# A change to a kernel

A Trainium2 kernel in Tile for eight cores. Each change is traced through the code before it is run; then its result is given, and at the end why.

## The inputs

From the reference program:

~~~python
kernel_name = 'mk_sandwich_d1_jaxref_r4_3a0c24'
~~~

The reference program's inputs, by name, type and shape, before any split over the cores:

~~~text
L0_attn_x: bfloat16 [16, 1024, 256]
L0_attn_Wq: bfloat16 [256, 256]
L0_attn_Wk: bfloat16 [256, 256]
L0_attn_Wv: bfloat16 [256, 256]
L0_attn_Wo: bfloat16 [256, 256]
L0_attn_lambda_q1: bfloat16 [8]
L0_attn_lambda_k1: bfloat16 [8]
L0_attn_lambda_q2: bfloat16 [8]
L0_attn_lambda_k2: bfloat16 [8]
L0_attn_subln_g: bfloat16 [16]
L0_ffn_gate_w: bfloat16 [32, 256]
L0_ffn_gate_b: bfloat16 [32]
L0_ffn_w1: bfloat16 [32, 257, 1024]
L0_ffn_w2: bfloat16 [32, 1025, 256]
~~~

## The kernel

This version passes the check below.

~~~python
import math
import ml_dtypes
import numpy as np
import concourse.bass as bass
import concourse.tile as tile
from concourse import mybir
from concourse.kernels.custom_comms.mesh import tile_mesh_einops_device
from concourse.libnrt import PhysicalAddress
from concourse.replica_groups import get_dma_mask_from_physical, logical_to_physical_core_id
BF = mybir.dt.bfloat16
F32 = mybir.dt.float32
F16 = mybir.dt.float16
I16 = mybir.dt.int16
ACT = mybir.ActivationFunctionType
ALU = mybir.AluOpType
AX = mybir.AxisListType
GROUPS = [list(range(8))]
S = 1024
NT = 8
D = 256
LAMBDA_INIT = 0.8 - 0.6 * math.exp(-0.3 * 12)
EPS = 1e-5
SC = 128.0 * math.log2(math.e)
EXP_BIAS = float(round(127 * 128 - 128 * math.log2(1.5 * 1.0009)))
DVE_STEPS = (1, 6, 9, 14)
FREQ = np.array([1.0, 10.0, 100.0, float.fromhex("0x1.f40002p+9")], np.float32)
SAFE = 60.0
def input_shard_spec():
    ax = ("core_a", "core_b", "hbm")
    return {
        "L0_attn_x": (ax, None, None),
        "L0_ffn_w1": (ax, None, None),
        "L0_ffn_w2": (ax, None, None),
    }
def rope_tables():
    p = np.arange(128)
    col = np.arange(S)
    tok = (col % 128) * 8 + col // 128
    ang = (tok.astype(np.float32)[None, :] * FREQ[(p % 8) // 2][:, None]).astype(np.float32)
    ang = ang.astype(np.float64)
    return np.cos(ang).astype(np.float16), np.sin(ang).astype(np.float16)
def kernel(tc: tile.TileContext, ins: dict, outs: list) -> None:
    from contextlib import ExitStack
    with ExitStack() as ctx:
        _kernel(ctx, tc, ins, outs)
def _kernel(ctx, tc, ins, outs):
    nc = tc.nc
    V, A, G, PE = nc.vector, nc.scalar, nc.gpsimd, nc.tensor
    x_in = ins["L0_attn_x"]
    w1_in, w2_in = ins["L0_ffn_w1"], ins["L0_ffn_w2"]
    out = outs[0]
    const = ctx.enter_context(tc.sbuf_pool(name="const", bufs=1))
    pb = ctx.enter_context(tc.sbuf_pool(name="pb", bufs=2))
    pp = ctx.enter_context(tc.sbuf_pool(name="pp", bufs=11))
    wk = ctx.enter_context(tc.sbuf_pool(name="wk", bufs=2))
    ps_sc = ctx.enter_context(tc.psum_pool(name="ps_sc", bufs=3))
    ps_acc = ctx.enter_context(tc.psum_pool(name="ps_acc", bufs=1))
    ps_m = ctx.enter_context(tc.psum_pool(name="ps_m", bufs=1))
    def inline(arr, name):
        return nc.inline_tensor(np.ascontiguousarray(arr), name=name)
    xs = [pb.tile([128, NT, D], BF, name="xt") for _ in range(2)]
    xv = [x_in[b, :, :].rearrange("(p t) d -> p t d", p=128) for b in range(2)]
    for h in range(4):
        nc.sync.dma_start(out=xs[0][:, 2 * h : 2 * h + 2], in_=xv[0][:, 2 * h : 2 * h + 2])
    wq = {}
    ident = const.tile([128, 128], BF, name="ident")
    for nm in ("Wk", "Wq", "Wv", "Wo"):
        w = const.tile([128, 2, D], BF, name="w_" + nm)
        nc.scalar.dma_start(out=w[:], in_=ins["L0_attn_" + nm][:, :].rearrange("(k p) n -> p k n", p=128))
        wq[nm] = w
        if nm == "Wk":
            nc.scalar.dma_start(out=ident[:], in_=inline(np.eye(128).astype(ml_dtypes.bfloat16), "c_ident")[:, :])
    cos_np, sin_np = rope_tables()
    cosT = const.tile([128, S], F16, name="cosT")
    sinT = const.tile([128, S], F16, name="sinT")
    nc.sync.dma_start(out=cosT[:], in_=inline(cos_np, "c_cos")[:, :])
    nc.sync.dma_start(out=sinT[:], in_=inline(sin_np, "c_sin")[:, :])
    p_ = np.arange(128)
    misc_np = np.zeros((128, 8), np.float32)
    for j in range(4):
        misc_np[:, j] = np.where((p_ % 32) // 8 == j, SC / math.sqrt(8.0), 0.0)
    cmisc = const.tile([128, 8], F32, name="cmisc")
    nc.sync.dma_start(out=cmisc[:], in_=inline(misc_np, "c_misc")[:, :])
    oneh_np = np.zeros((4, 4, 32), np.float32)
    for a in range(4):
        oneh_np[a, a, :] = 1.0
    oneh = const.tile([4, 4, 32], BF, name="oneh")
    nc.sync.dma_start(out=oneh[:], in_=inline(oneh_np.astype(ml_dtypes.bfloat16), "c_oneh")[:, :, :])
    blk = const.tile([128, 16], BF, name="blk")
    blk_np = (p_[:, None] // 8 == np.arange(16)[None, :]).astype(ml_dtypes.bfloat16)
    nc.sync.dma_start(out=blk[:], in_=inline(blk_np, "c_blk")[:, :])
    mhalf = const.tile([128, 16], F32, name="mhalf")
    V.memset(mhalf[:], -0.5)
    lamv = const.tile([128, 4, 8], BF, name="lamv")
    for i, nm in enumerate(("lambda_q1", "lambda_k1", "lambda_q2", "lambda_k2")):
        nc.sync.dma_start(out=lamv[:, i, :], in_=ins["L0_attn_" + nm][:].partition_broadcast(128))
    gsub = const.tile([128, 1], BF, name="gsub")
    for r in range(8):
        nc.gpsimd.dma_start(out=gsub[16 * r : 16 * r + 16, :], in_=ins["L0_attn_subln_g"][:].unsqueeze(1))
    gw = const.tile([32, D], BF, name="gw")
    nc.sync.dma_start(out=gw[:], in_=ins["L0_ffn_gate_w"][:, :])
    gb = const.tile([32, 1], BF, name="gb")
    nc.sync.dma_start(out=gb[:], in_=ins["L0_ffn_gate_b"][:].unsqueeze(1))
    gbf = const.tile([32, 1], F32, name="gbf")
    V.tensor_copy(gbf[:], gb[:])
    w1s = const.tile([128, 4, 2, 1024], BF, name="w1s")
    w2s = const.tile([128, 4, 8, D], BF, name="w2s")
    b1s = const.tile([4, 1024], BF, name="b1s")
    b2s = const.tile([4, D], BF, name="b2s")
    def load_ffn(after):
        for a in range(4):
            V.tensor_copy(w1s[0:1, a, 0, 0:1], after)
            V.tensor_copy(w2s[0:1, a, 0, 0:1], after)
            nc.sync.dma_start(out=w1s[:, a], in_=w1_in[a, 0:256, :].rearrange("(k p) h -> p k h", p=128))
            nc.sync.dma_start(out=w2s[:, a], in_=w2_in[a, 0:1024, :].rearrange("(k p) h -> p k h", p=128))
        nc.sync.dma_start(out=b1s[:], in_=w1_in[:, 256, :])
        nc.sync.dma_start(out=b2s[:], in_=w2_in[:, 1024, :])
    wr = {}
    for nm in ("Wq", "Wk"):
        w = const.tile([128, 2, D], BF, name="wr_" + nm)
        V.tensor_scalar_mul(w[:, :, 0::2], wq[nm][:, :, 1::2], -1.0)
        V.tensor_copy(w[:, :, 1::2], wq[nm][:, :, 0::2])
        wr[nm] = w
    st_ = {"wide": True, "now": 0}
    def mt(shape, dtype, name):
        if st_["wide"]:
            return ps_sc.tile(shape, dtype, name=name, tag="sc")
        return ps_m.tile(shape, dtype, name=name, tag="m")
    late = {}
    def setup_late():
        gs = const.tile([128, 1], F32, name="gs")
        V.tensor_scalar_mul(gs[:], gsub[:], 1.0 - LAMBDA_INIT)
        wo = const.tile([128, 2, D], BF, name="wo")
        V.tensor_scalar_mul(wo[:], wq["Wo"][:], gs[:])
        lp = const.tile([128, 2, 8], F32, name="lp")
        V.tensor_tensor(lp[:], lamv[:, 0::2, :], lamv[:, 1::2, :], ALU.mult)
        ls = const.tile([128, 2], F32, name="ls")
        V.tensor_reduce(ls[:], lp[:], AX.X, ALU.add)
        le = const.tile([128, 2], F32, name="le")
        A.activation(le[:], ls[:], ACT.Exp)
        nlam = const.tile([128, 1], F32, name="nlam")
        V.tensor_tensor(nlam[:], le[:, 1:2], le[:, 0:1], ALU.subtract)
        V.tensor_scalar_add(nlam[:], nlam[:], -LAMBDA_INIT)
        gwT = const.tile([128, 2, 32], BF, name="gwT")
        gp = mt([128, 2, 32], BF, "gp")
        for k in range(2):
            PE.transpose(gp[:, k, :], gw[:, 128 * k : 128 * k + 128], ident[:32, :32])
        V.tensor_copy(gwT[:], gp[:])
        late.update(wo=wo, nlam=nlam, gwT=gwT)
    def rstd_of(mv, n):
        ve = wk.tile([128, NT], F32, name="ve", bufs=4)
        G.tensor_scalar(ve[:, :n], mv[:, :, 1], EPS, None, ALU.add)
        rs = wk.tile([128, NT], F32, name="rs", bufs=4)
        G.tensor_tensor(rs[:, :n], ve[:, :n], mhalf[:, :n], ALU.pow)
        return rs
    def ln_stats(src, n):
        mv = wk.tile([128, NT, 2], F32, name="mv", bufs=4)
        for t in range(n):
            st = wk.tile([128, 6], F32, name="st", bufs=4)
            V.bn_stats(st[:], src(t))
            V.bn_aggr(mv[:, t, :], st[:])
        return mv[:, :n, :], rstd_of(mv[:, :n, :], n)
    class Batch:
        pass
    HOLD, EVAC, WAIT = -1, -2, -3
    def par(*gens):
        live = [[g, 0] for g in gens]
        while live:
            if st_["wide"]:
                live.append(live.pop(0))
            it = next((it for it in live if it[1] <= st_["now"]), None)
            if it:
                try:
                    n = next(it[0]) or 1
                    while n < 0 and not st_["wide"]:
                        yield n
                        n = next(it[0]) or 1
                    it[1] = st_["now"] + max(n, 1) - 1
                except StopIteration:
                    live.remove(it)
                    continue
            yield
    def prep_ln(B, b):
        xt = xs[b]
        B.xn = pb.tile([128, NT, D], BF, name="xn", tag="xn", bufs=1)
        for h in range(4):
            mv, rs = ln_stats(lambda t: xt[:, 2 * h + t, :], 2)
            yield 2
            for t in range(2):
                eng = G if t and st_["wide"] else V
                eng.tensor_scalar(
                    B.xn[:, 2 * h + t, :], xt[:, 2 * h + t, :], mv[:, t, 0:1], rs[:, t : t + 1], ALU.subtract, ALU.mult
                )
            yield
    def load_x1():
        V.tensor_copy(xs[1][0:1, 0, 0:1], Bs[0].kT[0:1, 0, 0:1])
        nc.sync.dma_start(out=xs[1][:], in_=xv[1])
        yield 4
    def prep_xT(B):
        B.xT = pb.tile([128, 2, S], BF, name="xT", bufs=1)
        for t2 in range(4):
            tp = mt([128, 2, 2, 128], BF, "tp")
            for k in range(2):
                for t in range(2):
                    PE.transpose(tp[:, k, t, :], B.xn[:, 2 * t2 + t, 128 * k : 128 * k + 128], ident[:])
            yield EVAC
            V.tensor_copy(B.xT[:, :, 256 * t2 : 256 * t2 + 256], tp[:].rearrange("p k t c -> p k (t c)"))
            yield
    def prep_qk(B, c):
        if c == 0:
            B.kT = pb.tile([128, 2, S], BF, name="kT")
            B.qm = []
            B.big = pb.tile([128, 2, 2, 4], F32, name="big")
            G.memset(B.big[:], 0.0)
        wide = st_["wide"]
        qc = pb.tile([128, 4, S], BF, name="qm", bufs=4)
        B.qm.append(qc)
        n = 512 if wide else 256
        order = [(nm, h) for nm in ("Wk", "Wq") for h in range(S // n)]
        if wide:
            order = [("Wk", 0), ("Wq", 0), ("Wk", 1), ("Wq", 1)]
        add = V if wide else G
        for nm, h in order:
            sl = slice(n * h, n * h + n)
            ts = []
            pa = mt([128, 2, n], F32, "pa")
            for z, w in ((0, wq[nm]), (1, wr[nm])):
                for k in range(2):
                    PE.matmul(pa[:, z, :], w[:, k, 128 * c : 128 * c + 128], B.xT[:, k, sl], start=(k == 0), stop=(k == 1))
                if z == 0:
                    yield HOLD
            yield EVAC
            for z, tab in ((0, cosT), (1, sinT)):
                t1 = wk.tile([128, n], F32, name="t1", bufs=3)
                V.tensor_tensor(t1[:], pa[:, z, :], tab[:, sl], ALU.mult)
                ts.append(t1)
            if nm == "Wk":
                add.tensor_tensor(B.kT[:, c, sl], ts[0][:], ts[1][:], ALU.add)
            else:
                qT = wk.tile([128, n], BF, name="qT", bufs=2)
                yield
                V.tensor_tensor(qT[:], ts[0][:], ts[1][:], ALU.add)
                V.tensor_reduce(B.big[:, c, 1, h : h + 1], qT[:], AX.X, ALU.max, apply_absolute_value=True)
                for j in range(4):
                    V.tensor_scalar_mul(qc[:, j, sl], qT[:], cmisc[:, j : j + 1])
            yield
    def guard(B):
        for c in range(2):
            V.tensor_reduce(B.big[:, c, 0, 0:1], B.kT[:, c, :], AX.X, ALU.max, apply_absolute_value=True)
            yield
        red = wk.tile([128, 2, 2], F32, name="red", bufs=1)
        V.tensor_reduce(red[:], B.big[:], AX.X, ALU.max)
        pr = wk.tile([128, 2, 128], BF, name="pr", bufs=1)
        for c in range(2):
            V.tensor_tensor(
                pr[:, c, :],
                red[:, c, 0:1].broadcast_to([128, 128]),
                red[:, c, 1:2].broadcast_to([128, 128]),
                ALU.mult,
            )
        yield 2
        pg = mt([128, 2, 16], F32, "pg")
        for c in range(2):
            PE.matmul(pg[:, c, :], pr[:, c, :], blk[:], start=True, stop=True)
        yield EVAC
        mx = wk.tile([128, 1], F32, name="mx", bufs=1)
        V.tensor_reduce(mx[:], pg[:].rearrange("p c g -> p (c g)"), AX.X, ALU.max)
        V.tensor_scalar(mx[:], mx[:], SAFE * math.sqrt(8.0), None, ALU.is_le)
        B.unsafe = pb.tile([128, 1], mybir.dt.int32, name="unsafe")
        V.tensor_scalar(B.unsafe[:], mx[:], 0.5, None, ALU.is_lt)
        yield
    def fallback():
        for B, tag in zip(Bs, ("xn", "xT")):
            B.slow = pb.tile([128, NT, D], BF, name="slow" + tag, tag=tag, bufs=1)
            G.memset(B.slow[:], 0.0)
        either = wk.tile([1, 1], mybir.dt.int32, name="either", bufs=1)
        V.tensor_tensor(either[:], Bs[0].unsafe[0:1, :], Bs[1].unsafe[0:1, :], ALU.max)
        yield 4
        reg = nc.values_load(either[0:1, 0:1], min_val=0, max_val=1)
        yield 2
        with tc.If(reg > 0):
            for B in Bs:
                attention_with_max(B)
        yield
    def attention_with_max(B):
        with tc.For_i(0, 2, 1) as jj:
            with tc.For_i(0, NT, 1) as t:
                for c in range(2):
                    qd = wk.tile([128, 2, 128], BF, name="qd", bufs=1)
                    for jl in range(2):
                        V.tensor_copy(qd[:, jl : jl + 1, :], B.qm[c][:, bass.ds(2 * jj + jl, 1), bass.ds(128 * t, 128)])
                    for i in range(4):
                        vd = wk.tile([128, NT, 17], BF, name="vd", bufs=1)
                        V.tensor_copy(vd[:], B.va[:, :, bass.ds(17 * (8 * c + 2 * i) + 17 * jj, 17)])
                        oo = wk.tile([128, 2, 17], F32, name="oo", bufs=1)
                        for jl in range(2):
                            s = ps_sc.tile([128, 2, 512], F32, name="s", tag="sc")
                            for x in range(2):
                                PE.matmul(
                                    s[:, x, :],
                                    qd[32 * i : 32 * i + 32, jl, :],
                                    B.kT[32 * i : 32 * i + 32, c, 512 * x : 512 * x + 512],
                                    start=True,
                                    stop=True,
                                )
                            nm = wk.tile([128, 1], F32, name="nmx", bufs=1)
                            V.tensor_reduce(nm[:], s[:], AX.XY, ALU.max)
                            V.tensor_scalar_mul(nm[:], nm[:], -1.0 / SC)
                            Ps = wk.tile([128, 2, 512], I16, name="Ps", tag="ex_m", bufs=1)
                            A.activation(Ps[:].bitcast(BF), s[:], ACT.Exp, bias=nm[:], scale=1.0 / SC)
                            Pf = Ps[:].bitcast(BF).rearrange("p a b -> p (a b)")
                            tp = mt([128, NT, 128], BF, "tps")
                            for kt in range(NT):
                                PE.transpose(tp[:, kt, :], Pf[:, 128 * kt : 128 * kt + 128], ident[:])
                            PT = wk.tile([128, 2, 512], I16, name="PT", tag="ex_e", bufs=1)
                            Tf = PT[:].bitcast(BF).rearrange("p a b -> p (a b)")
                            V.tensor_copy(Tf, tp[:].rearrange("p k q -> p (k q)"))
                            po = ps_sc.tile([128, 17], F32, name="pos", tag="sc")
                            for kt in range(NT):
                                PE.matmul(po[:], Tf[:, 128 * kt : 128 * kt + 128], vd[:, kt, :], start=(kt == 0), stop=(kt == NT - 1))
                            V.tensor_copy(oo[:, jl, :], po[:])
                        rc = wk.tile([128, 2], F32, name="rcs", bufs=1)
                        V.reciprocal(rc[:].unsqueeze(2), oo[:, :, 16:17])
                        V.tensor_scalar_mul(rc[:, 1:2], rc[:, 1:2], late["nlam"][:])
                        for jl in range(2):
                            V.tensor_scalar_mul(oo[:, jl, 0:16], oo[:, jl, 0:16], rc[:, jl : jl + 1])
                        V.tensor_tensor(oo[:, 0, 0:16], oo[:, 0, 0:16], oo[:, 1, 0:16], ALU.add)
                        V.tensor_tensor(oo[:, 1, 0:16], oo[:, 0, 0:16], oo[:, 0, 0:16], ALU.mult)
                        ss = wk.tile([128, 1], F32, name="sss", bufs=1)
                        V.tensor_reduce(ss[:], oo[:, 1, 0:16], AX.X, ALU.add)
                        G.tensor_scalar(ss[:], ss[:], 1.0 / 16.0, EPS, ALU.mult, ALU.add)
                        G.tensor_tensor(ss[:], ss[:], mhalf[:, 0:1], ALU.pow)
                        V.tensor_scalar_mul(
                            B.slow[:, bass.ds(t, 1), bass.ds(16 * jj + 16 * (8 * c + 2 * i), 16)],
                            oo[:, 0:1, 0:16],
                            ss[:],
                        )
    def prep_v(B):
        B.va = pb.tile([128, NT, 288], BF, name="va")
        vh = B.va[:, :, 0:272].rearrange("p t (h e) -> p t h e", e=17)
        eng = V if st_["wide"] else G
        eng.memset(vh[:, :, :, 16:17], 1.0)
        eng.memset(B.va[:, :, 272:288], 0.0)
        for t in range(NT):
            pv = mt([128, D], F32, "pv")
            for k in range(2):
                PE.matmul(pv[:], B.xT[:, k, 128 * t : 128 * t + 128], wq["Wv"][:, k, :], start=(k == 0), stop=(k == 1))
            yield EVAC
            V.tensor_copy(vh[:, t, :, 0:16], pv[:].rearrange("p (h e) -> p h e", e=16))
            yield
    def normalise(B, hf, c, jj, oTs):
        T = mt([128, 2, 4, 128], BF, "T")
        for jl in range(2):
            for t in range(4):
                PE.transpose(T[:, jl, t, :], oTs[jl][:, 128 * t : 128 * t + 128], ident[:])
            if jl == 0:
                yield HOLD
        yield EVAC
        Tv = T[:].rearrange("p j t (i e) -> p (j t i) e", i=4)
        rc = wk.tile([128, 32], F32, name="rc")
        V.reciprocal(rc[:].unsqueeze(2), Tv[:, :, 16:17])
        V.tensor_scalar_mul(rc[:, 16:32], rc[:, 16:32], late["nlam"][:])
        o = wk.tile([128, 32, 16], F32, name="o", tag="o")
        V.tensor_tensor(o[:], Tv[:, :, 0:16], rc[:].unsqueeze(2).broadcast_to([128, 32, 16]), ALU.mult)
        a = wk.tile([128, 16, 16], F32, name="a")
        G.tensor_tensor(a[:], o[:, 0:16, :], o[:, 16:32, :], ALU.add)
        sq = o[:, 0:16, :]
        G.tensor_tensor(sq, a[:], a[:], ALU.mult)
        yield 3
        ss = wk.tile([128, 16], F32, name="ss")
        V.tensor_reduce(ss[:], sq, AX.X, ALU.add)
        G.tensor_scalar(ss[:], ss[:], 1.0 / 16.0, EPS, ALU.mult, ALU.add)
        rm = wk.tile([128, 16], F32, name="rm")
        G.tensor_tensor(rm[:], ss[:], mhalf[:], ALU.pow)
        G.tensor_tensor(
            B.anv[:, 4 * hf : 4 * hf + 4, c, :, jj, :],
            a[:].rearrange("p (t i) e -> p t i e", t=4),
            rm[:].rearrange("p (t i) -> p t i", t=4).unsqueeze(3).broadcast_to([128, 4, 4, 16]),
            ALU.mult,
        )
        yield
    def post_alloc(B):
        B.x1 = pb.tile([128, NT, D], F32, name="x1", bufs=1)
        B.xg = pb.tile([128, NT, D], BF, name="xg", bufs=1)
        B.lgs = pb.tile([32, S], F32, name="lgs", bufs=1)
        B.W = pb.tile([32, S], BF, name="W", bufs=1)
    def post(B, b, hf):
        while bk.urgent:
            yield WAIT
        I32 = mybir.dt.int32
        V.copy_predicated(
            B.an[:, 4 * hf : 4 * hf + 4, :].rearrange("p t d -> p (t d)").bitcast(I32),
            B.unsafe[:].broadcast_to([128, 2 * D]),
            B.slow[:, 4 * hf : 4 * hf + 4, :].rearrange("p t d -> p (t d)").bitcast(I32),
        )
        if hf == 0:
            post_alloc(B)
        yield from par(*[post_pair(B, b, 4 * hf + 2 * t2) for t2 in range(2)])
    def normal(dst, src, mv, rs):
        if not st_["wide"]:
            for t in range(2):
                V.tensor_scalar(dst[:, t, :], src[:, t, :], mv[:, t, 0:1], rs[:, t : t + 1], ALU.subtract, ALU.mult)
            return
        nmr = wk.tile([128, 2], F32, name="nmr", bufs=4)
        V.scalar_tensor_tensor(nmr[:], mv[:, :, 0], -1.0, rs[:, :2], ALU.mult, ALU.mult)
        for t in range(2):
            A.activation(dst[:, t, :], src[:, t, :], ACT.Identity, scale=rs[:, t : t + 1], bias=nmr[:, t : t + 1])
    def norm_add(po, dst, other, tmp=None):
        tmp = dst if tmp is None else tmp
        if st_["wide"]:
            mv, rs = ln_stats(lambda t: po[:, t, :], 2)
            yield
            normal(tmp, po, mv, rs)
            yield
            V.tensor_tensor(dst, tmp, other, ALU.add)
        else:
            V.tensor_copy(tmp, po[:])
            mv, rs = ln_stats(lambda t: tmp[:, t, :], 2)
            yield 3
            normal(tmp, tmp, mv, rs)
            G.tensor_tensor(dst, tmp, other, ALU.add)
    def post_pair(B, b, t0):
        tp = mt([128, 2, 2, 128], BF, "tpa")
        for k in range(2):
            for t in range(2):
                PE.transpose(tp[:, k, t, :], B.an[:, t0 + t, 128 * k : 128 * k + 128], ident[:])
        aT = wk.tile([128, 2, 2, 128], BF, name="aT")
        yield EVAC
        V.tensor_copy(aT[:], tp[:])
        yield
        po = mt([128, 2, D], F32, "po")
        for t in range(2):
            for k in range(2):
                PE.matmul(po[:, t, :], aT[:, k, t, :], late["wo"][:, k, :], start=(k == 0), stop=(k == 1))
            if t == 0:
                yield HOLD
        x1 = B.x1[:, t0 : t0 + 2, :]
        yield EVAC
        yield from norm_add(po, x1, xs[b][:, t0 : t0 + 2, :])
        yield 3
        mv, rs = ln_stats(lambda t: x1[:, t, :], 2)
        yield 3
        normal(B.xg[:, t0 : t0 + 2, :], x1, mv, rs)
        yield 2
        tg = mt([128, 2, 2, 128], BF, "tpg")
        for k in range(2):
            for t in range(2):
                PE.transpose(tg[:, k, t, :], B.xg[:, t0 + t, 128 * k : 128 * k + 128], ident[:])
        gT = wk.tile([128, 2, 256], BF, name="gT")
        yield EVAC
        V.tensor_copy(gT[:], tg[:].rearrange("p k t c -> p k (t c)"))
        yield
        pl = mt([32, 256], F32, "pl")
        for k in range(2):
            PE.matmul(pl[:], late["gwT"][:, k, :], gT[:, k, :], start=(k == 0), stop=(k == 1))
        yield EVAC
        V.tensor_scalar(B.lgs[:, 128 * t0 : 128 * t0 + 256], pl[:], gbf[:], None, ALU.add)
        yield
    def moe(B, b):
        bg = pb.tile([32, 2, S], F32, name="bg", tag="qm", bufs=4)
        rep, pe = bg[:, 0, :], bg[:, 1, :]
        lgs = B.lgs[:]
        m8 = wk.tile([32, 8], F32, name="m8")
        V.max(m8[:], lgs)
        V.match_replace(rep, m8[:], lgs, -3.0e38)
        nm = wk.tile([32, 1], F32, name="nm")
        V.tensor_scalar_mul(nm[:], m8[:, 0:1], -1.0)
        ssum = wk.tile([32, 1], F32, name="ssum")
        A.activation(pe, lgs, ACT.Exp, bias=nm[:], accum_out=ssum[:])
        yield 1
        V.tensor_tensor(rep, rep, lgs, ALU.not_equal)
        yield 3
        rsm = wk.tile([32, 1], F32, name="rsm")
        V.reciprocal(rsm[:], ssum[:])
        V.scalar_tensor_tensor(B.W[:], pe, rsm[:], rep, ALU.mult, ALU.mult)
        yield 2
        wt = wk.tile([128, NT, 32], BF, name="wt", bufs=1)
        wp = mt([128, NT, 32], BF, "wp")
        for t in range(NT):
            PE.transpose(wp[:, t, :], B.W[:, 128 * t : 128 * t + 128], ident[:32, :32])
        yield EVAC
        V.tensor_copy(wt[:], wp[:])
        yield
        pm = mt([32, D], F32, "pm")
        for t in range(NT):
            PE.matmul(pm[:], wt[:, t, :], B.xg[:, t, :], start=(t == 0), stop=(t == NT - 1))
            if t % 2 and t < 7:
                yield HOLD
        mg = wk.tile([32, D], BF, name="mg", bufs=1)
        yield EVAC
        V.tensor_copy(mg[:], pm[:])
        mr = wk.tile([32, D], BF, name="mr", bufs=1)
        tile_mesh_einops_device(tc, mr[:], mg[:], rearrange="R (S a) c -> S (R a) c", sizes={"a": 4}, replica_groups=GROUPS)
        yield 5
        mT = wk.tile([128, 2, 4, 32], BF, name="mT", bufs=1)
        G.memset(mT[:], 0.0)
        tp = mt([128, 2, 32], BF, "tpr")
        for k in range(2):
            PE.transpose(tp[:, k, :], mr[:, 128 * k : 128 * k + 128], ident[:32, :32])
        yield EVAC
        V.tensor_copy(mT[:, :, :, 0:8].rearrange("p k a r -> p k r a"), tp[:].rearrange("p k (r a) -> p k r a", a=4))
        yield 2
        hs = wk.tile([128, S], BF, name="hs", bufs=1)
        for q in range(4):
            sl = slice(256 * q, 256 * q + 256)
            ph = mt([128, 256], F32, "ph")
            for k in range(2):
                for a in range(4):
                    PE.matmul(ph[32 * a : 32 * a + 32, :], mT[:, k, a, :], w1s[:, a, k, sl], start=(k == 0), stop=False)
            for a in range(4):
                PE.matmul(ph[32 * a : 32 * a + 32, :], oneh[:, a, :], b1s[:, sl], start=False, stop=True)
            yield EVAC
            V.tensor_copy(hs[:, sl], ph[:])
            yield
        yield 1
        A.activation(hs[:], hs[:], ACT.Gelu)
        yield 3
        hT = wk.tile([128, 8, 128], BF, name="hT", bufs=1)
        for q in range(2):
            th = mt([128, 4, 128], BF, "th")
            for k in range(4):
                PE.transpose(th[:, k, :], hs[:, 128 * (4 * q + k) : 128 * (4 * q + k) + 128], ident[:])
            yield EVAC
            V.tensor_copy(hT[:, 4 * q : 4 * q + 4, :], th[:])
            yield
        yield 1
        po2 = mt([128, D], F32, "po2")
        for k in range(8):
            for a in range(4):
                PE.matmul(po2[32 * a : 32 * a + 32, :], hT[:, k, 32 * a : 32 * a + 32], w2s[:, a, k, :], start=(k == 0), stop=False)
            if k % 2:
                yield HOLD
        for a in range(4):
            PE.matmul(po2[32 * a : 32 * a + 32, :], oneh[:, a, :], b2s[:], start=False, stop=True)
        os_ = wk.tile([128, D], BF, name="os_", bufs=1)
        yield EVAC
        V.tensor_copy(os_[:], po2[:])
        oall = wk.tile([32, D], BF, name="oall", bufs=1)
        with tc.collective(replica_groups=GROUPS, shared_outs=[oall[:]], sems=1) as cc:
            (recv,) = cc.sems
            inc = 0
            for a in range(4):
                inc += cc.remote_dma_broadcast_einops(
                    oall[a::4, :], os_[32 * a : 32 * a + 8, :], remote_sem=recv, rearrange="R S c -> S R c"
                )
            cc.wait_inc(recv, inc, acquire=[oall[:]])
        yield 5
        y = pb.tile([128, NT, D], BF, name="y", tag="xn", bufs=1)
        if not st_["wide"]:
            yield from par(*[final(B, b, y, oall, w) for w in range(2)])
            return
        evs = [pb.tile([128, 8, 2, D], BF, name="ev", tag="qm", bufs=4) for _ in range(4)]
        with tc.collective(replica_groups=GROUPS, shared_outs=[ev[:] for ev in evs], sems=4) as cc:
            run(par(*[final(B, b, y, oall, w, (cc, evs)) for w in range(2)]))
    def final(B, b, y, oall, w, direct=None):
        for t2 in (w, w + 2):
            po = mt([128, 2, D], F32, "po")
            for t in range(2):
                tt = 2 * t2 + t
                PE.matmul(po[:, t, :], B.W[:, 128 * tt : 128 * tt + 128], oall[:], start=True, stop=True)
            yo = wk.tile([128, 2, D], F32, name="yo")
            yield EVAC
            yield from norm_add(po, y[:, 2 * t2 : 2 * t2 + 2, :], B.x1[:, 2 * t2 : 2 * t2 + 2, :], yo[:])
            if direct:
                emit_direct(b, y, t2, *direct)
            else:
                emit(b, y, t2)
            yield
    ov = out[:, :, :].rearrange("(r b) (p t) d -> b p r t d", b=2, p=128)
    def emit_direct(b, y, h2, cc, evs):
        ev = evs[h2]
        piece = y[:, 2 * h2 : 2 * h2 + 2]
        for arm in tc.SwitchCoreId([mybir.EngineType.Pool, mybir.EngineType.SP], n=128):
            rank = arm.logical % 8
            if rank:
                root = PhysicalAddress.from_phys(logical_to_physical_core_id(arm.logical - rank))
                cc.remote_dma(
                    ev[:, rank].rearrange("p t d -> p (t d)"),
                    piece.rearrange("p t d -> p (t d)"),
                    remote_sem=cc.sems[h2],
                    pid=root.pnc,
                    routing_id=root.rid,
                    dma_engine_mask=get_dma_mask_from_physical(arm.pa.phys, root.phys),
                )
            else:
                cc.wait_entry_barrier(synchronizes=[ev[:]])
                inc = 0
                for r in range(1, 8):
                    src = logical_to_physical_core_id(arm.logical + r)
                    inc += get_dma_mask_from_physical(src, arm.pa.phys).bit_count()
                cc.wait_inc(cc.sems[h2], inc, acquire=[ev[:]])
                tl = slice(2 * h2, 2 * h2 + 2)
                for r in range(8):
                    nc.sync.dma_start(out=ov[b, :, r, tl], in_=ev[:, r] if r else piece)
    def emit(b, y, h2):
        tl = slice(2 * h2, 2 * h2 + 2)
        ev = pb.tile([128, 8, 2, D], BF, name="ev", tag="qm", bufs=4)
        tile_mesh_einops_device(
            tc,
            ev[:].rearrange("p r t d -> p r (t d)"),
            y[:, tl].rearrange("p t d -> p (t d)"),
            repeat="R p c -> S p R c",
            replica_groups=GROUPS,
        )
        for r in range(8):
            q = nc.scalar if st_["wide"] and r % 2 else nc.sync
            q.dma_start(out=ov[b, :, r, tl], in_=ev[:, r])
    class Background:
        def __init__(self):
            self.q = []
            self.urgent = []
            self.side = []
            self.ready = {"q": 0, "urgent": 0, "side": 0}
            self.held = None
            self.evac = False
        def start(self):
            if self.held and self.evac:
                self.step()
        def add(self, gen, front=False):
            (self.urgent if front else self.q).append(gen)
        def step(self, names=("urgent", "q", "side")):
            for name in (self.held,) if self.held else names:
                gens = getattr(self, name)
                if self.ready[name] > st_["now"] and not self.held:
                    continue
                while gens:
                    try:
                        n = next(gens[0]) or 1
                    except StopIteration:
                        print("BGDONE", gens[0].gi_code.co_name if hasattr(gens[0],"gi_code") else "", name, len(bk_log))
                        gens.pop(0)
                        self.held = None
                        continue
                    if n == WAIT:
                        break
                    self.held = name if n < 0 else None
                    self.evac = n == EVAC
                    self.ready[name] = st_["now"] + n - 1
                    return
        def drain(self, gen):
            while gen in self.q:
                self.ready = dict.fromkeys(self.ready, 0)
                self.step(("q", "side"))
    bk_log = []
    bk = Background()
    def attention_step_qk(B, n, hf, c, j, kt):
        out_ = []
        scs = [ps_sc.tile([128, 2, 512], F32, name="sc", tag="sc") for _ in range(2)]
        for i in range(4):
            PE.matmul(
                scs[i // 2][:, i % 2, :],
                B.kT[32 * i : 32 * i + 32, c, 128 * kt : 128 * kt + 128],
                B.qm[c][32 * i : 32 * i + 32, j, 512 * hf : 512 * hf + 512],
                start=True,
                stop=True,
            )
        todo = None
        for u, sc in enumerate(scs):
            P = pp.tile([128, 2, 512], BF, name="P")
            if u and n % 16 in DVE_STEPS:
                t = wk.tile([128, 2, 512], I16, name="ex_t", bufs=1)
                V.tensor_scalar(t[:], sc[:], EXP_BIAS, 0.0, ALU.add, ALU.max)
                todo = (P, t)
            else:
                A.activation(P[:], sc[:], ACT.Exp, scale=1.0 / SC)
            out_.append(P)
        return out_, todo
    def exp_dve(P, t):
        m = wk.tile([128, 2, 512], I16, name="ex_m", bufs=1)
        e = wk.tile([128, 2, 512], I16, name="ex_e", bufs=1)
        V.tensor_scalar(m[:], t[:], 0x007F, 0x3F00, ALU.bitwise_and, ALU.bitwise_or)
        V.tensor_scalar(e[:], t[:], 0x7F80, None, ALU.bitwise_and)
        V.tensor_tensor(m[:].bitcast(BF), t[:].bitcast(BF), m[:].bitcast(BF), ALU.mult)
        V.tensor_tensor(P[:], e[:].bitcast(BF), m[:].bitcast(BF), ALU.add)
    def attention_step_pv(B, acc, c, j, kt, Ps):
        for i in range(4):
            H = c * 8 + 2 * i + j // 2
            PE.matmul(
                acc[32 * i : 32 * i + 32, :], B.va[:, kt, 17 * H : 17 * H + 32], Ps[i // 2][:, i % 2, :], start=(kt == 0), stop=(kt == NT - 1)
            )
    def run(gen):
        for _ in gen:
            pass
    Bs = [Batch(), Batch()]
    run(prep_ln(Bs[0], 0))
    run(prep_xT(Bs[0]))
    run(prep_qk(Bs[0], 0))
    run(prep_v(Bs[0]))
    setup_late()
    st_["wide"] = False
    need = {}
    def later(key, *gens):
        need[key] = gens[-1]
        for g in gens:
            bk.add(g)
    def when(ready, gen):
        while not ready():
            yield WAIT
        yield from gen
    def mark(gen, B, name):
        yield from gen
        B.done.add(name)
    for B in Bs:
        B.done = set()
    later((0, 1), mark(prep_qk(Bs[0], 1), Bs[0], "qk"))
    later((1, 0), when(lambda: "ln" in Bs[1].done, prep_xT(Bs[1])), prep_qk(Bs[1], 0), prep_v(Bs[1]))
    later((1, 1), mark(prep_qk(Bs[1], 1), Bs[1], "qk"), when(lambda: all("guard" in B.done for B in Bs), fallback()))
    bk.side += [load_x1(), mark(prep_ln(Bs[1], 1), Bs[1], "ln")]
    bk.side += [when(lambda B=B: "qk" in B.done, mark(guard(B), B, "guard")) for B in Bs]
    steps = [
        (b, hf, c, j, kt)
        for b in range(2)
        for hf in range(2)
        for c in range(2)
        for j in range(4)
        for kt in range(NT)
    ]
    LAG = 4
    with tc.manual_schedule(engines={mybir.EngineType.PE, mybir.EngineType.DVE}):
        pend = []
        oTs = []
        acc = ended = todo = None
        seen = set()
        for n in range(len(steps) + LAG):
            st_["now"] = n
            if ended:
                ended()
                ended = None
            bk_log.append(n)
            bk.start()
            if todo:
                exp_dve(*todo)
                todo = None
            if n < len(steps):
                b, hf, c, j, kt = steps[n]
                if (b, c) in need and (b, c) not in seen:
                    seen.add((b, c))
                    bk.drain(need[(b, c)])
                Ps, todo = attention_step_qk(Bs[b], n, hf, c, j, kt)
                pend.append((steps[n], Ps))
            if n == 8:
                load_ffn(pend[0][1][0][0:1, 0, 0:1])
            if n >= LAG:
                (b, hf, c, j, kt), Ps = pend.pop(0)
                B = Bs[b]
                if kt == 0:
                    acc = ps_acc.tile([128, 512], F32, name="acc")
                    if j == 0 and c == 0 and hf == 0:
                        B.an = pb.tile([128, NT, D], BF, name="an")
                        B.anv = B.an[:].rearrange("p t (c i jj e) -> p t c i jj e", c=2, i=4, jj=2)
                attention_step_pv(B, acc, c, j, kt, Ps)
                if kt == NT - 1:
                    def ended(acc=acc, B=B, b=b, hf=hf, c=c, j=j):
                        oT = wk.tile([128, 512], BF, name="oT", bufs=4)
                        V.tensor_copy(oT[:], acc[:])
                        oTs.append(oT)
                        if j % 2:
                            bk.add(normalise(B, hf, c, j // 2, oTs[-2:]), front=True)
                            if j == 3 and c == 1:
                                bk.add(post(B, b, hf))
                                if hf == 1:
                                    bk.add(moe(B, b))
            if not ended:
                bk.step()
        ended()
    st_["wide"] = True
    bk.held = None
    while bk.urgent:
        st_["now"] += 100
        bk.step(("urgent",))
    bk.q = [par(*bk.q[:-1])] + bk.q[-1:]
    while bk.urgent or bk.held or bk.q or bk.side:
        st_["now"] += 100
        bk.step()
~~~

## The check

Each version is built for the chip and then run in the instruction-level simulator with its race detector on. The run must end, and the outputs must be finite and agree with the reference within bounds. A version can fail by a data race, a semaphore race, a deadlock, NaN or inf, wrong values, a read of memory that it has not written, or a refusal by the build. The simulator fills memory that was never written with NaN and refuses most reads of bytes that still belong to an earlier tile. Tile gives a tile its slot at its first write; tiles of one tag take their slots in the order in which the code first writes them, while other ready work may be reordered; a deadlock over slots is found when the kernel is built.

## Change 1, to the kernel above

~~~diff
--- before.py
+++ after.py
@@ -380,12 +380,11 @@
         )
         yield
     def post_alloc(B):
-        B.x1 = pb.tile([128, NT, D], F32, name="x1", bufs=1)
+        B.x1 = pb.tile([128, NT, D], F32, name="x1", bufs=2)
         B.xg = pb.tile([128, NT, D], BF, name="xg", bufs=1)
         B.lgs = pb.tile([32, S], F32, name="lgs", bufs=1)
-        B.W = pb.tile([32, S], BF, name="W", bufs=1)
     def post(B, b, hf):
-        while bk.urgent:
+        while bk.urgent or not Bs[0].slow:
             yield WAIT
         I32 = mybir.dt.int32
         V.copy_predicated(
@@ -393,7 +392,7 @@
             B.unsafe[:].broadcast_to([128, 2 * D]),
             B.slow[:, 4 * hf : 4 * hf + 4, :].rearrange("p t d -> p (t d)").bitcast(I32),
         )
-        if hf == 0:
+        if not B.x1:
             post_alloc(B)
         yield from par(*[post_pair(B, b, 4 * hf + 2 * t2) for t2 in range(2)])
     def normal(dst, src, mv, rs):
@@ -457,6 +456,7 @@
         V.tensor_scalar(B.lgs[:, 128 * t0 : 128 * t0 + 256], pl[:], gbf[:], None, ALU.add)
         yield
     def moe(B, b):
+        B.W = pb.tile([32, S], BF, name="W", bufs=1)
         bg = pb.tile([32, 2, S], F32, name="bg", tag="qm", bufs=4)
         rep, pe = bg[:, 0, :], bg[:, 1, :]
         lgs = B.lgs[:]
@@ -702,6 +702,7 @@
         B.done.add(name)
     for B in Bs:
         B.done = set()
+        B.slow = B.x1 = None
     later((0, 1), mark(prep_qk(Bs[0], 1), Bs[0], "qk"))
     later((1, 0), when(lambda: "ln" in Bs[1].done, prep_xT(Bs[1])), prep_qk(Bs[1], 0), prep_v(Bs[1]))
     later((1, 1), mark(prep_qk(Bs[1], 1), Bs[1], "qk"), when(lambda: all("guard" in B.done for B in Bs), fallback()))
@@ -757,9 +758,11 @@
                         if j % 2:
                             bk.add(normalise(B, hf, c, j // 2, oTs[-2:]), front=True)
                             if j == 3 and c == 1:
-                                bk.add(post(B, b, hf))
-                                if hf == 1:
-                                    bk.add(moe(B, b))
+                                if hf == 0:
+                                    bk.side.append(mark(post(B, b, 0), B, "post"))
+                                else:
+                                    bk.add(post(B, b, 1))
+                                    bk.add(when(lambda B=B: "post" in B.done, moe(B, b)))
             if not ended:
                 bk.step()
         ended()
@@ -768,7 +771,8 @@
     while bk.urgent:
         st_["now"] += 100
         bk.step(("urgent",))
-    bk.q = [par(*bk.q[:-1])] + bk.q[-1:]
+    bk.q = [par(*bk.side, *bk.q[:-1])] + bk.q[-1:]
+    bk.side = []
     while bk.urgent or bk.held or bk.q or bk.side:
         st_["now"] += 100
         bk.step()
~~~

### Trace

1. Hunks in order.
- `post_alloc`: `x1` goes from `bufs=1` to `bufs=2` in SBUF pool `pb`; `W` leaves this function.
- `post`: the first loop also waits on `not Bs[0].slow`; the allocation guard becomes `if not B.x1`.
- `moe`: allocates `B.W` (tag `W`, one slot) at its start.
- Setup: `B.slow = B.x1 = None`.
- Main loop: `post(B, b, 0)` goes to `bk.side` under `mark(..., "post")`; `post(B, b, 1)` and a `when`-gated `moe` go to `bk.q`.
- Tail: `par` also takes `bk.side`, which is then emptied.

2. New names. `B.slow` is None until `fallback` sets it for both batches. `B.x1` is set by whichever half runs first. `W` is first written by `V.scalar_tensor_tensor(B.W[:], ...)`, and its readers (the `wp` transposes and `final`) come later in `moe`. No unbound name is reached.

3. Can the background loop stick? `bk.side` holds `load_x1`, `prep_ln`, guard 0, guard 1, and then `post(0,0)`, appended at n = 68. It is FIFO, so both guards finish before `post(0,0)` can wait. `fallback` needs only the guards. `bk.drain(need[(1,1)])` at n = 160 steps q and side, which reach those guards. `moe(0)` waits for "post", and its WAIT lets side run. No Python loop is endless.

4. Does `post(0,0)` still follow the `If`? `fallback` assigns `B.slow`, memsets it, then does `yield 4`. While q is not ready, side may emit `copy_predicated` before `with tc.If(reg > 0)`. It then reads the memset zeros, which are written bytes. With `unsafe` equal to 0 nothing is copied. Only unsafe inputs would come out wrong, and the printed inputs do not show whether any are. This is a possible value fault.

5. `xg` and `lgs` keep one slot. Could `post(1,0)` write them on DVE before `moe(0)` has read batch 0's? PE and DVE are under `manual_schedule`, so that would be a cycle. Estimated trips: `prep_qk(1,1)` ends near n = 116, `fallback` runs near 128, `post(0,1)` runs near 136 to 160, `post(0,0)` finishes near 180, and `moe(0)` emits its last `pm` matmul near 195. `post(1,0)` is appended at n = 196, behind `post(0,0)`, and waits for `urgent`. Even if these estimates slip, q goes before side. Before `pm`, `moe` leaves about one idle slot (its `yield 3`), and its `HOLD`s bar side altogether. `post_pair` needs about six slots before it writes `B.xg`. That order closes the question.

6. The one-slot PSUM tag `m`, with q and side interleaved. A generator holding an `m` tile yields HOLD or EVAC, so `self.held` names its list, and `for name in (self.held,)` lets nothing else step before the evacuation. `par` passes the negative values through when not wide. No second `m` tile opens in between.

7. `aT` and `gT` have two slots. Non-wide `par` picks the first live pair that is ready, so after `V.tensor_copy(aT[:], tp[:])` the leading pair goes on to `po` before the other starts. One `par` therefore has one `aT` open. A q `par` and a side `par` give two, for two slots. The leading pair reaches `gT` first in the same way. `mv` and `rs` have four slots for at most four pairs. These fit.

8. `W` has one slot. `moe(1)` sits behind `moe(0)` in q, and at the tail it is `bk.q[-1:]`, after the `par`. Batch 0's `W` is last read in `final` of `moe(0)`, which comes earlier in the code.

9. Space. `x1` is 8 × 256 × 4 = 8192 bytes per partition, so the second slot adds 8192. `W` keeps its 2048. The growth is not small, so the pools are added up, padded to 32 bytes.

10. `const`: ident 256, four weights 4096, cos and sin 4096, oneh 256, gw 512, `w1s` 16384, `w2s` 16384, b1s and b2s 2560, two `wr` 2048, wo 1024, gwT 128. The small ones are cmisc 32, blk 32, mhalf 64, lamv 64, gsub 32, gb 32, gbf 32, gs 32, lp 64, ls 32, le 32 and nlam 32, together 480. Total 48224.

11. `pb` before the change: xt 8192, xn 4096, xT 4096, kT 8192, `qm` 4 × 8192 = 32768, big 128, unsafe 64, va 9216, x1 8192, xg 4096, lgs 4096, W 2048, an 8192. Total 93376; after the change, 101568.

12. `pp`: 11 × 2048 = 22528.

13. `wk`:
- Statistics (ve 128, rs 128, mv 256, st 128): 640. `t1` 3 × 2048 = 6144 from the wide phase. qT 2048.
- Guard tiles (red 32, pr 512, mx 32) and either 32: 608.
- Slow path: qd 512, vd 288, oo 160, nmx 32, rcs 32, sss 32 = 1056. ex_m, ex_e and ex_t: 6144.
- normalise: rc 256, o 4096, a 2048, ss 128, rm 128 = 6656. nmr 128. aT and gT 4096.
- moe: four small tags 256; wt, mg, mr, mT 2048; hs and hT 4096; os_ and oall 1024; yo 4096. oT 4096.
- Total 43136.

14. Sum before: 48224 + 93376 + 22528 + 43136 = 207264. The Trainium skill's SBUF page gives 224 KiB active per partition on trn2, less 16 KiB for the DMA descriptor scratch: 208 KiB, or 212992 bytes. The passing kernel fits with 5728 to spare. After the change: 215456, which is 2464 over.

15. Does anything give the bytes back? Slots are reserved per tag as `bufs` times the largest tile, and all pools stay open through `ctx`. `x1` shares no tag, and moving `W` releases nothing. The scratch is in use, since `nc.gpsimd.dma_start(out=gsub...)` goes through the software descriptor path. Any buffer inside `tile_mesh_einops_device`, not shown, would only add.

16. Weighing. The ordering changes mostly close. Step 4 is a weakness for unsafe inputs only. The second `x1` slot exceeds the per-partition budget on every schedule and is met at build time, before any run. The forecast is a refusal for lack of SBUF space. What remains uncertain is the exact usable limit: at the full 224 KiB the total would fit.

Verdict before the run: the build refuses it (chance of passing: 17 in 100).

### Result

The version was refused by the build.

~~~text
ValueError: Not enough space for pool "wk" with 42.125 kb per partition, max_allocated=0 in MemoryType.SB. There was 39.5625 kb per partition left
Pool allocated at kernel.py:75
~~~

## Trying a fix

Steps 9 to 15 found this. The message's 42.125 kb is the 43136 bytes of "wk", and 39.5625 kb is 40512 bytes left for it, so the second `x1` slot overruns by 2624 bytes, 160 more than counted. The slot must stay, so the 2624 bytes are here to come from tiles with disjoint lives.

~~~diff
--- before.py
+++ after.py
@@ -501,5 +501,6 @@
         V.tensor_copy(mT[:, :, :, 0:8].rearrange("p k a r -> p k r a"), tp[:].rearrange("p k (r a) -> p k r a", a=4))
         yield 2
-        hs = wk.tile([128, S], BF, name="hs", bufs=1)
+        hh = pb.tile([128, 2, S], BF, name="hh", tag="xn", bufs=1)
+        hs = hh[:, 0, :]
         for q in range(4):
             sl = slice(256 * q, 256 * q + 256)
@@ -514,7 +515,7 @@
             yield
         yield 1
-        A.activation(hs[:], hs[:], ACT.Gelu)
+        A.activation(hs, hs, ACT.Gelu)
         yield 3
-        hT = wk.tile([128, 8, 128], BF, name="hT", bufs=1)
+        hT = hh[:, 1, :].rearrange("p (k c) -> p k c", c=128)
         for q in range(2):
             th = mt([128, 4, 128], BF, "th")
~~~

`hs` and `hT` leave "wk", which falls to 39040 bytes, 1472 below the 40512 left; tag `xn` already has 4096 bytes. `slow` of batch 0 is last read in `post` before `moe(0)`, and `hT` is last read before `y` is written, so the single slot changes hands in code order. The risks are an ordering fault hidden by the refusal, such as one over `xg`, or more pairs than expected in the tail's `par`, and step 4's weakness for unsafe inputs, which stays. Chance of passing: 66 in 100.

The patched version passed the check.

The pass confirms that the space now suffices and shows no second fault on this input; the patched version was not run on a chip. It cures the shortage and keeps the second `x1` slot. It gives up an overlap: batch 1's `hs` now waits for the last read of batch 0's `y`. Step 4's order remains to be mended: `post` waits for `Bs[0].slow`, set before the `If` is emitted.

## Why change 1 failed

A pool reserves, for each tag, `bufs` times its largest tile, and all pools here stay open through `ctx`; the rule comes from the language and the code. Moving `B.W` therefore frees nothing. With one `x1` slot, "wk" fitted with 5568 bytes over, which is less than the 8192 bytes that the second slot adds.

On a chip. The build refuses this version, so no program exists and nothing reaches a chip.

The trace in hindsight. The forecast before the run was right, by the right cause. Steps 9 to 13 and step 15 decided it, with the comparison of step 14, and the total of step 13 matches the message exactly.

Step 14 is false in two figures: "2464 over" should be 2624, and "5728 to spare" should be 5568. Its item sums recount correctly, but its limit of 212992, from the size of about 208 KiB that the Trainium skill's SBUF page gives, is 160 bytes above the 212832 that the message implies. The printed lines do not explain those 160 bytes.

The result settles the doubt of step 16: the full 224 KiB is not available.

Step 5 closed on estimated trips; the pass agrees with its conclusion but does not confirm the estimates. The weakness of step 4, `copy_predicated` possibly emitted before `with tc.If(reg > 0)`, still stands in the patched version. The pass does not settle it, because the printed inputs do not show whether any of them are unsafe.

To carry over. When a change raises `bufs` on a tile in a kernel whose pools all stay open, add up every pool in padded bytes per tag against the usable SBUF per partition, and count a moved allocation as freeing nothing while its tag remains.
